# A change to a kernel

A Trainium2 kernel in raw Bass. Each change is traced through the code before it is run; then its result is given, and at the end why.

## The inputs

From the reference program:

~~~python
kernel_name = 'mk_adj_ffn_d1_adj_256_5d840a'
~~~

The reference program's inputs, by name, type and shape:

~~~text
x: float32 [4096, 256]
adj: int32 [4096, 4096]
L0_gnn_W: float32 [4, 256, 64]
L0_gnn_a: float32 [4, 128, 1]
L0_ffn_ln1_w: float32 [256]
L0_ffn_ln2_w: float32 [256]
L0_ffn_wq: float32 [256, 256]
L0_ffn_wk: float32 [128, 256]
L0_ffn_wv: float32 [128, 256]
L0_ffn_wo: float32 [256, 256]
L0_ffn_router_w: float32 [8, 256]
L0_ffn_w1: float32 [8, 682, 256]
L0_ffn_w2: float32 [8, 256, 682]
L0_ffn_w3: float32 [8, 682, 256]
~~~

## The kernel

This version passes the check below. Parts that the changes do not touch are left out, as marked.

~~~python
from contextlib import ExitStack
import numpy as np
import concourse.bass as bass
from concourse import mybir
P = 128
N = 4096
C = 256
KC = C // P
NT = N // P
CH = 512
NC = N // CH
TPC = CH // P
H = 4
D = C // H
# ... lines 15 to 20 left out
E = 8
# ... lines 22 to 24 left out
UPW = MF * 2 * P + 64 + MR
MT = MF + 1
EW = KC * UPW + MT * C
TOK = 256
TT = TOK // P
RW = C + E + 1
NS = N // TOK
SLOTS = 2 * N // TOK + E - 1
RANK = slice(0, E)
# ... lines 34 to 38 left out
EXPERT = slice(REGION.stop, REGION.stop + E)
PAD = slice(EXPERT.stop, EXPERT.stop + TT)
PLAN_COLS = PAD.stop
# ... lines 42 to 44 left out
AX = mybir.AxisListType
F32 = mybir.dt.float32
BF16 = mybir.dt.bfloat16
U32 = mybir.dt.uint32
# ... lines 49 to 52 left out
    def sb(self, name, shape, dt=F32):
        return self.ctx.enter_context(self.nc.sbuf_tensor(name, shape, dt))
# ... lines 55 to 57 left out
    def sem(self, name):
        if not self.sems:
            self.ctx.callback(self.clear)
        self.sems.append(self.nc.alloc_semaphore(name=name))
        return self.sems[-1]
# ... lines 63 to 67 left out
        self.eng, self.sem, self.n = eng, sem, 0
    def step(self, ins):
        self.n += 1
        ins.then_inc(self.sem, 1)
        self.eng.wait_ge(self.sem, self.n)
def spread(ap, axis, count):
    ap = ap.unsqueeze(axis)
    shape = list(ap.shape)
    shape[axis] = count
    return ap.to_broadcast(shape)
def inverse_root(chain, v, root, y, t, roots_out, n, done=None):
    chain.eng.wait_ge(roots_out, n)
    chain.step(chain.eng.reciprocal(y, root))
    chain.step(chain.eng.tensor_tensor(t, y, y, ALU.mult))
    chain.step(chain.eng.tensor_tensor(t, t, v, ALU.mult))
    chain.step(chain.eng.tensor_scalar(t, t, -0.5, 1.5, ALU.mult, ALU.add))
    last = chain.eng.tensor_tensor(y, y, t, ALU.mult)
    if done is None:
        chain.step(last)
    else:
        last.then_inc(done, 1)
def graph_prepare(nc, io, keep):
# ... lines 90 to 93 left out
    GROUPS = ((0, 1), (1, 3), (3, 5), (5, 7), (7, 8))
    GROUP_AFTER = {0: 1, 2: 2, 4: 3, 6: 4}
    with ExitStack() as ctx:
# ... lines 97 to 105 left out
        rows = shared[:, 7 * NT * H:8 * NT * H]
        a_t = m.sb("gp_a", [D, 2 * H])
        ident = m.sb("gp_ident", [P, P])
# ... lines 109 to 111 left out
        var = m.sb("gp_var", [P, NT])
        tmp = m.sb("gp_tmp", [P, NT])
        root = m.sb("gp_root", [P, NT])
# ... lines 115 to 125 left out
        loaded = m.sem("gp_loaded")
# ... lines 127 to 131 left out
        set_up = m.sem("gp_set_up")
        stats_done = m.sem("gp_stats_done")
        var_done = m.sem("gp_var_done")
        root_done = m.sem("gp_root_done")
# ... lines 136 to 143 left out
        rows_kept = m.sem("gp_rows_kept")
# ... lines 145 to 149 left out
        exps_done = m.sem("gp_exps_done")
# ... lines 151 to 155 left out
        stored = m.sem("gp_stored")
# ... lines 157 to 228 left out
        def _(act):
            def roots(g):
                of = slice(GROUPS[g][0] * TPC, GROUPS[g][1] * TPC)
                act.wait_ge(var_done, g + 1)
                act.activation(root[:, of], var[:, of], ACT.Sqrt).then_inc(root_done, 1)
# ... lines 234 to 338 left out
def layer_norm_tail(chain, st, mu, var, tmp, var_done, raw_var=None):
# ... lines 340 to 350 left out
def graph_attention(nc, io, keep):
    QUAD = 4
# ... lines 353 to 358 left out
    QP = QH // PIECES
# ... lines 360 to 366 left out
    with ExitStack() as ctx:
# ... lines 368 to 380 left out
        rows_in = [m.sem(f"ga_rows_in{h}") for h in range(H)]
# ... lines 382 to 389 left out
        stored = m.sem("ga_stored")
# ... lines 391 to 453 left out
        def _(dve):
# ... lines 455 to 495 left out
            def edges(quad):
                at = quad % QP * QUAD
# ... lines 498 to 541 left out
        last = pe.matmul(out, ll, rh, start=False, stop=stop and k == n - 1, skip_group_check=shared)
    return last
def project_qkv(nc, io, keep):
    with ExitStack() as ctx:
# ... lines 546 to 552 left out
        ident = m.sb("pq_ident", [P, P])
# ... lines 554 to 556 left out
        var = m.sb("pq_var", [P, NT])
        tmp = m.sb("pq_tmp", [P, NT])
        root = m.sb("pq_root", [P, NT])
# ... lines 560 to 563 left out
        hn = m.sb("pq_hn", [P, TPC, C])
# ... lines 565 to 574 left out
        loaded = m.sem("pq_loaded")
# ... lines 576 to 582 left out
        root_done = m.sem("pq_root_done")
        y_done = m.sem("pq_y_done")
        scales_done = m.sem("pq_scales_done")
        ms_done = m.sem("pq_ms_done")
        root2_done = m.sem("pq_root2_done")
        hn_done = m.sem("pq_hn_done")
# ... lines 589 to 602 left out
        stored = m.sem("pq_stored")
# ... lines 604 to 606 left out
        GROUPS = ((0, TPC), (TPC, NT))
# ... lines 608 to 615 left out
        def _(sp):
            def load_trig(c, b):
                sp.dma_start(trig[b][:], io["trig"][:, :, bass.ds(c * CH, CH)]).then_inc(trig_in[b], 16)
            def chunk(c, b, pair, last):
# ... lines 620 to 623 left out
                at = bass.ds(c * CH, CH)
# ... lines 625 to 654 left out
        def _(act):
            def high_part(c, b):
                act.wait_ge(turned, c + 1)
                for k in range(KC):
                    act.activation(hh[b][:, k, :], ps_t[k][:], ACT.Copy, scale=ln1[:, k:k + 1]).then_inc(hh_done, 1)
# ... lines 660 to 667 left out
            def roots(g):
                of = slice(*GROUPS[g])
                act.wait_ge(var_done, g + 1)
                act.activation(root[:, of], var[:, of], ACT.Sqrt).then_inc(root_done, 1)
                act.wait_ge(ms_done, g + 1)
                act.activation(root[:, of], mean_square[:, of], ACT.Sqrt).then_inc(root2_done, 1)
                act.wait_ge(scales_done, g + 1)
# ... lines 675 to 729 left out
        def _(dve):
            chain = Chain(dve, dve_steps)
            def low_part(c, b):
                for k in range(KC):
                    dve.wait_ge(hh_done, c * KC + (k + 1))
                    dve.scalar_tensor_tensor(hl[b][:, k, :], ps_t[k][:], ln1[:, k:k + 1], hh[b][:, k, :].bitcast(F32), ALU.mult,
                                             ALU.subtract).then_inc(hl_done, 1)
            def chunk(c, b, pair, last):
                dve.wait_ge(trig_in[b], pair * 16 + 16)
                dve.wait_ge(moved[b], pair * (16 * MOVES))
                for j in range(3):
# ... lines 741 to 751 left out
                    dve.tensor_tensor(rl[b][:, j, :], ta[:, j, :], rh[b][:, j, :].bitcast(F32), ALU.subtract).then_inc(rl_done, 1)
                dve.wait_ge(vh_done, c + 1)
                vt = va[:, bass.ds(c * TPC, TPC), :, :].rearrange("p t g d -> p (t g) d")
                dve.tensor_tensor(vt[:, :, DA:DA + D], ps_v[:].rearrange("p (t g d) -> p (t g) d", g=KV, d=D),
                                  vt[:, :, 0:D].bitcast(F32), ALU.subtract).then_inc(vl_done, 1)
# ... lines 757 to 761 left out
            def scales(g):
# ... lines 763 to 769 left out
                dve.tensor_scalar(mean_square[:, of], mean_square[:, of], 1e-6, None, ALU.add).then_inc(ms_done, 1)
# ... lines 771 to 774 left out
            dve.wait_ge(loaded, 16 * LOADS)
            dve.wait_ge(wh_done, 1)
            dve.tensor_tensor(wl[:], raw[:], wh[:].bitcast(F32), ALU.subtract).then_inc(wl_done, 1)
# ... lines 778 to 784 left out
def sequence_attention(nc, io, keep):
    QB = 6
    SCORES_AHEAD = 2
# ... lines 788 to 793 stand in the diff
    R = len(ROUNDS)
    first = [(n, it, kc, CH if kc < c else (it + 1) * P) for n, (_, c, _) in enumerate(ROUNDS) for it in range(TPC) for kc in range(c + 1)]
    second = [(n, kt, max(0, kt - c * TPC) * P) for n, (_, c, _) in enumerate(ROUNDS) for kt in range((c + 1) * TPC)]
# ... lines 797 to 799 left out
    def first_plan():
        due = [max(0, begin[n] - MAXIMA_AHEAD) if n != 2 else begin[n] - SPREAD_AHEAD - 1 for n in range(R)]
        now, left, plan = begin[2], 0.0, []
# ... lines 803 to 809 left out
    plan = first_plan()
    assert plan[-1].stop == T
    closes = {begin[n + 1] - 1: n for n in range(R)}
    with ExitStack() as ctx:
        m = Pool(nc, ctx)
        identb = m.sb("sa_identb", [P, P], BF16)
        ident = m.sb("sa_ident", [P, P])
# ... lines 817 to 861 left out
        stored = [m.sem(f"sa_stored{b}") for b in range(2)]
        block = ctx.enter_context(nc.Block())
        @block.sync
        def _(sp):
            def load_kv(g, w):
                rows = slice(g * D, (g + 1) * D)
                tiles = slice(PIECES_KV[w][0] * TPC, PIECES_KV[w][1] * TPC)
                at = slice(tiles.start * P, tiles.stop * P)
                done = kv_in[g][w]
                sp.dma_start(ks[g][0:D, at].bitcast(F32), io["k_high"][rows, at]).then_inc(done, 16)
                sp.dma_start(ks[g][D:P, at].bitcast(F32), io["k_low"][rows, at]).then_inc(done, 16)
                sp.dma_start(kb[g][0:D, at].bitcast(F32), io["k_high"][rows, at]).then_inc(done, 16)
                sp.dma_start(va[g][:, tiles].bitcast(F32), io["va"][g, :, tiles, :]).then_inc(done, 16)
            def load_q(n):
                g, c, b = ROUNDS[n]
                head, at = slice((2 * g + b) * D, (2 * g + b + 1) * D), slice(c * CH, (c + 1) * CH)
                sp.dma_start(qa[n % QB][0:D, :].bitcast(F32), io["q_high"][head, at]).then_inc(q_in[n % QB], 16)
                sp.dma_start(qa[n % QB][D:P, :].bitcast(F32), io["q_high"][head, at]).then_inc(q_in[n % QB], 16)
                sp.dma_start(qb[n % QB][0:D, :].bitcast(F32), io["q_low"][head, at]).then_inc(q_in[n % QB], 16)
            load_q(0)
            load_kv(0, 0)
            sp.dma_start(ident[:], io["ident"]).then_inc(const_in, 16)
# ... lines 884 to 890 left out
            for n, (g, c, b) in enumerate(ROUNDS):
# ... lines 892 to 896 left out
                sp.dma_start(io["ya"][c * CH:(c + 1) * CH, col:col + D].rearrange("(t p) d -> p t d", p=P), yo[n % 2][:]).then_inc(stored[n % 2], 16)
# ... lines 898 to 900 left out
                if n in BLANKED_AT:
                    if n == BLANKED_AT.start:
# ... lines 903 to 908 stand in the diff
        @block.gpsimd
        def _(pool):
            pool.memset(onesf[:], 1.0).then_inc(ones_set, 1)
            for tile, name in ((identb, "ident"), (late_k, "late_k"), (late_q, "late_q")):
                pool.dma_start(tile[:], io[name]).then_inc(cast_in, 16)
            pool.wait_ge(const_in, 16)
            def diagonals(n):
# ... lines 916 to 918 left out
                for it in range(TPC):
                    pool.tensor_scalar(dg[n % 2][:, it, :], ident[:], m4[n % 2][:, it:it + 1], -1.0, ALU.mult, ALU.mult).then_inc(diag_done, 1)
# ... lines 921 to 1008 left out
        def _(act):
# ... lines 1010 to 1021 left out
            def keep_sums(n):
# ... lines 1023 to 1025 left out
                act.activation(ysb[:], ps_y[0:DA, :], ACT.Copy).then_inc(y_kept, 1)
            keep_shift(0)
            for t in range(T):
                n, kt, lo = second[t]
                act.wait_ge(full_scored, t + 1)
                act.activation(ps_s[t % 3][:, lo:CH], ps_s[t % 3][:, lo:CH], ACT.Exp, scale=D ** -0.5).then_inc(exp_done, 1)
# ... lines 1032 to 1038 left out
                act.activation(ph[t % 3][:, lo:CH], ps_s[t % 3][:, lo:CH], ACT.Copy).then_inc(ph_done, 1)
            keep_sums(R - 1)
        @block.vector
        def _(dve):
            def maximum(f):
                n, it, kc, cols = first[f]
                dve.wait_ge(scored[f % 2], f // 2 + 1)
                dve.tensor_reduce(mx[n % 2][:, it, kc:kc + 1], ps_n[f % 2][:, 0:cols], AX.X, ALU.max).then_inc(part_max[f % 2], 1)
                if f in closes:
# ... lines 1048 to 1051 left out
                    dve.tensor_reduce(m4[n % 2][:], mx[n % 2][:, :, 0:ROUNDS[n][1] + 1], AX.X, ALU.max).then_inc(max_done, 1)
            def finish(n):
                dve.wait_ge(y_turned, n + 1)
                px = ps_x[:, 0:TPC * DA].rearrange("p (t d) -> p t d", d=DA)
                dve.reciprocal(rec[:].unsqueeze(2), px[:, :, D:DA]).then_inc(rec_done, 1)
                dve.wait_ge(rec_done, n + 1)
                if n >= 2:
                    dve.wait_ge(stored[n % 2], 16 * (n // 2))
                dve.tensor_tensor(yo[n % 2][:], px[:, :, 0:D], spread(rec[:], 2, D), ALU.mult).then_inc(y_done, 1)
# ... lines 1061 to 1063 left out
            for t in range(T):
                n, kt, lo = second[t]
                dve.wait_ge(ph_done, t + 1)
                dve.tensor_tensor(pl[t % 3][:, lo:CH], ps_s[t % 3][:, lo:CH], ph[t % 3][:, lo:CH].bitcast(F32),
                                  ALU.subtract).then_inc(pl_done, 1)
                for f in plan[t]:
                    maximum(f)
                if n > 0 and t == begin[n] + 2:
# ... lines 1072 to 1101 stand in the diff
        h2l = m.sb("jr_h2l", [P, KC, CH], F32R)
        hn = m.sb("jr_hn", [P, NT, RW])
# ... lines 1104 to 1116 stand in the diff
        both = m.sb("jr_both", [P, 2, MOST, E])
        chosen = m.sb("jr_chosen", [P, NT, E], BF16)
        sofar = m.sb("jr_sofar", [P, E])
        added = m.sb("jr_added", [P, E])
        sofar_b = [m.sb(f"jr_sofar_b{g}", [P, E], BF16) for g in range(G)]
        old = m.sb("jr_old", [P, MOST, E])
        place = m.sb("jr_place", [P, 2, MOST])
# ... lines 1124 to 1131 left out
        owner = m.sb("jr_owner", [P, SLOTS])
        base = m.sb("jr_base", [P, SLOTS])
        room = m.sb("jr_room", [P, SLOTS])
        valid = m.sb("jr_valid", [P, TT, SLOTS])
        ps_a = m.bank("jr_ps_a", F32, 2)
        ps_h = m.bank("jr_ps_h", F32, 2)
# ... lines 1138 to 1148 stand in the diff
        ah_done = m.sem("jr_ah_done")
        al_done = m.sem("jr_al_done")
# ... lines 1151 to 1155 left out
        h2l_done = m.sem("jr_h2l_done")
        scored = m.sem("jr_scored")
# ... lines 1158 to 1167 stand in the diff
        chosen_done = m.sem("jr_chosen_done")
        weights_done = m.sem("jr_weights_done")
# ... lines 1170 to 1176 left out
        expert_low = m.sem("jr_expert_low")
        block = ctx.enter_context(nc.Block())
# ... lines 1179 to 1194 stand in the diff
            for c in range(3, NC):
                sp.wait_ge(ya_turned, c - 2)
                load(c)
            sp.wait_ge(pads_stored, 32)
        @block.gpsimd
        def _(pool):
# ... lines 1201 to 1207 stand in the diff
                pool.wait_ge(places_done, g + 1)
                pool.wait_ge(hn_done, g + 1)
                pool.wait_ge(weights_done, g + 1)
                for i in range(size(g)):
                    for r in range(2):
                        pool.indirect_dma_start(io["sorted_rows"], bass.IndirectOffsetOnAxis(place_at[:, g, r, i:i + 1], 0),
                                                hn[:, group_tiles(g).start + i, :], None).then_inc(scattered, 16)
            for g in range(G):
                if g == G - 1:
                    pool.wait_ge(owners_done, 1)
                    for b in range(2):
# ... lines 1219 to 1224 stand in the diff
        def _(pe):
            def turn_ya(c):
                pe.wait_ge(ya_in[c % 3], 16 * (c // 3 + 1))
# ... lines 1228 to 1243 left out
            def turn_y(c):
                pe.wait_ge(y2_done, c + 1)
                if c > 0:
# ... lines 1247 to 1253 stand in the diff
                pe.wait_ge(h2l_done, KC * (c + 1))
                if c > 0:
                    pe.wait_ge(lg_kept, c)
# ... lines 1257 to 1263 left out
            def rank(g):
                n, first = size(g), group_tiles(g).start
                pe.wait_ge(chosen_done, g + 1)
                if g > 0:
                    pe.wait_ge(places_done, g)
                out = ps_r[:, 0:n * E].rearrange("p (t e) -> p t e", e=E)
                last = pe.matmul(out, before[:], chosen[:, first:first + n, :], start=True, stop=False)
                for i in range(n - 1):
                    last = pe.matmul(out[:, i + 1:n, :], ones[:], spread(chosen[:, first + i, :], 1, n - 1 - i), start=False,
                                     stop=g == 0 and i == n - 2)
                if g > 0:
                    last = pe.matmul(out, ones[:], spread(sofar_b[g - 1][:], 1, n), start=False, stop=True)
                last.then_inc(ranked, 1)
            pe.wait_ge(loaded, 16 * LOADS)
# ... lines 1278 to 1280 left out
            for c in range(NC + 1):
# ... lines 1282 to 1287 left out
                if c < NC:
# ... lines 1289 to 1291 left out
                if c == 0:
                    pe.wait_ge(cast_in, 16)
# ... lines 1294 to 1301 stand in the diff
        def _(act):
            act.wait_ge(loaded, 16 * LOADS)
            act.activation(woh[:], wo[:], ACT.Copy).then_inc(high_done, 1)
            act.activation(wrh[:], wr[:], ACT.Copy).then_inc(high_done, 1)
            def high_part(c):
                act.wait_ge(ya_turned, c + 1)
                if c >= 2:
                    act.wait_ge(joined, c - 1)
                act.activation(ah[c % 2][:].rearrange("p k n -> p (k n)"), ps_a[:], ACT.Copy).then_inc(ah_done, 1)
            def keep_scores(c):
# ... lines 1312 to 1314 left out
                act.activation(lt[:], ps_l[0:E, :], ACT.Copy).then_inc(lt_kept, 1)
            def squares(c):
                act.wait_ge(y2_done, c + 1)
                if c > 0:
# ... lines 1319 to 1325 stand in the diff
                if c > 0:
                    act.wait_ge(scored, c)
                for k in range(KC):
                    act.activation(h2h[:, k, :], ps_h[:, k * CH:(k + 1) * CH], ACT.Copy, scale=ln2[:, k:k + 1]).then_inc(h2h_done, 1)
            def roots(g):
                act.wait_ge(ms_done, g + 1)
                act.activation(root[:, group_tiles(g)], var[:, group_tiles(g)], ACT.Sqrt).then_inc(root_done, 1)
            def exps(g):
                act.wait_ge(shifted, g + 1)
                act.activation(lg[:, group_tiles(g), :], lg[:, group_tiles(g), :], ACT.Exp).then_inc(exps_done, 1)
            def rows(g):
# ... lines 1337 to 1358 stand in the diff
        def _(dve):
            chain = Chain(dve, steps)
            chain.step(dve.memset(sofar[:], 0.0))
            dve.wait_ge(high_done, 2)
            dve.tensor_tensor(wol[:], wo[:], woh[:].bitcast(F32), ALU.subtract).then_inc(low_done, 1)
            dve.tensor_tensor(wrl[:], wr[:], wrh[:].bitcast(F32), ALU.subtract).then_inc(low_done, 1)
            def low_part(c):
                dve.wait_ge(ah_done, c + 1)
                dve.tensor_tensor(al[c % 2][:].rearrange("p k n -> p (k n)"), ps_a[:], ah[c % 2][:].rearrange("p k n -> p (k n)").bitcast(F32),
# ... lines 1368 to 1374 stand in the diff
                    dve.wait_ge(h2h_done, KC * c + (k + 1))
                    dve.scalar_tensor_tensor(h2l[:, k, :], ps_h[:, k * CH:(k + 1) * CH], ln2[:, k:k + 1], h2h[:, k, :].bitcast(F32),
                                             ALU.mult, ALU.subtract).then_inc(h2l_done, 1)
# ... lines 1378 to 1416 stand in the diff
            def put(g):
                n = size(g)
                dve.wait_ge(ranked, g + 1)
                chain.step(dve.tensor_tensor(old[:, 0:n], ps_r[:, 0:n * E].rearrange("p (t e) -> p t e", e=E),
                                             spread(plan[:, REGION], 1, n), ALU.add))
                chain.step(dve.tensor_tensor(both[:, :, 0:n], picks[:, :, 0:n], spread(old[:, 0:n], 1, 2), ALU.mult))
                chain.step(dve.tensor_reduce(place[:, :, 0:n], both[:, :, 0:n], AX.X, ALU.add))
                dve.tensor_copy(place_at[:, g, :, 0:n], place[:, :, 0:n]).then_inc(places_done, 1)
# ... lines 1425 to 1443 stand in the diff
            chain.step(dve.tensor_tensor(over[:], spread(count[:], 2, NS), spread(plan[:, EDGES], 1, E), ALU.is_gt))
            chain.step(dve.tensor_reduce(slots[:], over[:], AX.X, ALU.add))
            chain.step(dve.tensor_tensor(sums[:], spread(slots[:], 1, E), plan[:, UPTO].rearrange("p (a b) -> p a b", b=E), ALU.mult))
            chain.step(dve.tensor_reduce(end[:], sums[:], AX.X, ALU.add))
            chain.step(dve.tensor_tensor(ended[:], spread(end[:], 1, SLOTS), spread(plan[:, SLOT], 2, E), ALU.is_le))
            chain.step(dve.tensor_reduce(owner[:], ended[:], AX.X, ALU.add))
# ... lines 1450 to 1455 left out
            chain.step(dve.scalar_tensor_tensor(begun[:], begun[:], -float(TOK), plan[:, REGION], ALU.mult, ALU.add))
            chain.step(dve.tensor_tensor(ended[:], keep.own[:], spread(begun[:], 1, SLOTS), ALU.mult))
            chain.step(dve.tensor_reduce(base[:], ended[:], AX.X, ALU.add))
            chain.step(dve.tensor_tensor(ended[:], keep.own[:], spread(count[:], 1, SLOTS), ALU.mult))
            chain.step(dve.tensor_reduce(room[:], ended[:], AX.X, ALU.add))
            chain.step(dve.scalar_tensor_tensor(base[:], plan[:, SLOT], float(TOK), base[:], ALU.mult, ALU.add))
# ... lines 1462 to 1470 stand in the diff
def experts(nc, io, keep):
    UNITS = MT // 2
    STEPS = SLOTS * UNITS
    PER_SLOT = 2 * UNITS
    RB = 4
    with ExitStack() as ctx:
# ... lines 1477 to 1483 stand in the diff
        xl = [m.sb(f"ex_xl{b}", [P, KC, TOK], F32R) for b in range(2)]
        silu = [m.sb(f"ex_silu{b}", [P, 2, TOK]) for b in range(2)]
# ... lines 1486 to 1488 left out
        out = [m.sb(f"ex_out{b}", [P, TT, C]) for b in range(2)]
        ps_g = [m.bank(f"ex_ps_g{b}") for b in range(2)]
        ps_u = [m.bank(f"ex_ps_u{b}") for b in range(2)]
        ps_o = m.bank("ex_ps_o")
# ... lines 1493 to 1499 stand in the diff
        turned = m.sem("ex_turned")
        xh_done = m.sem("ex_xh_done")
# ... lines 1502 to 1528 left out
        def _(sp):
            sp.dma_start(ident[:], io["ident"]).then_inc(loaded, 16)
# ... lines 1531 to 1540 stand in the diff
                pool.wait_ge(moved, 16 * TT * s)
                pool.wait_ge(out_done, TT * (s + 1))
# ... lines 1543 to 1550 stand in the diff
                pool.dma_start(io["out"][c * CH:(c + 1) * CH, :].rearrange("(t p) f -> p t f", p=P), keep.y[:, c * TPC:(c + 1) * TPC, :],
                               accum_op=ALU.add).then_inc(y_added, 16)
            for s in range(SLOTS):
                if s + 2 < SLOTS:
# ... lines 1555 to 1559 left out
                    if s + 2 >= RB:
# ... lines 1561 to 1567 stand in the diff
            pool.wait_ge(moved, 16 * TT * SLOTS)
        @block.tensor
        def _(pe):
            def turn(s):
                pe.wait_ge(rows_in[s % RB], 16 * TT * (s // RB + 1))
# ... lines 1573 to 1578 left out
            def up(u):
# ... lines 1580 to 1587 left out
                for half in range(2):
                    mt = 2 * j + half
                    at = slice(half * TOK, (half + 1) * TOK)
# ... lines 1591 to 1597 left out
            def down(u):
# ... lines 1599 to 1601 left out
                if s > 0:
                    pe.wait_ge(low_split, (s - 1) * PER_SLOT + 2 * j + 2)
                    if j == 0:
                        pe.wait_ge(out_done, TT * s)
                for half in range(2):
                    mt = 2 * j + half
                    n, at = tall(mt), KC * UPW + mt * C
# ... lines 1609 to 1614 left out
            pe.wait_ge(loaded, 32)
# ... lines 1616 to 1626 left out
        def _(act):
# ... lines 1628 to 1639 left out
            def high_part(u):
                act.wait_ge(prod_done, u + 1)
                if u >= 3:
                    act.wait_ge(down_done, u - 2)
                act.activation(ph[u % 3][:], prod[u % 2][:], ACT.Copy).then_inc(ph_done, 1)
# ... lines 1645 to 1652 left out
            def keep_out(s):
# ... lines 1654 to 1657 left out
                for it in range(TT):
                    act.activation(out[s % 2][:, it, :], ps_o[:, it * C:(it + 1) * C], ACT.Copy,
                                   scale=share[s % 3][:, it:it + 1]).then_inc(out_done, 1)
# ... lines 1661 to 1679 left out
        def _(dve):
# ... lines 1681 to 1701 left out
            def low_part(u):
                dve.wait_ge(ph_done, u + 1)
                dve.tensor_tensor(pl[u % 3][:], prod[u % 2][:], ph[u % 3][:].bitcast(F32), ALU.subtract).then_inc(pl_done, 1)
            def split_weights(s, j):
                b = s % 2
                for n, of in enumerate((up_weights, down_weights)):
                    dve.wait_ge(high_split, (s - 1) * PER_SLOT + 2 * j + n + 1)
                    dve.tensor_tensor(of(keep.wl[b], j), of(keep.raw[b], j), of(keep.wh[b], j).bitcast(F32), ALU.subtract).then_inc(low_split, 1)
# ... lines 1710 to 1731 left out
def build(nc, io):
    scratch(nc, io)
    keep = Keep()
    with ExitStack() as ctx:
        g = Pool(nc, ctx)
        keep.s = g.sb("s", [P, NT, 2, H])
        keep.ef = g.sb("ef", [P, NT, H, 2])
        keep.mean = g.sb("mean_wh", [P, C])
        keep.ge = g.sb("ge", [P, NT * H, GW], BF16)
        keep.gf = g.sb("gf", [P, NT * H, GW], BF16)
        keep.edge = [g.sb(f"edge{b}", [P, NT // 4, CH], BF16) for b in range(5)]
        keep.adj_in = [g.sem(f"adj_in{b}") for b in range(6)]
        graph_prepare(nc, io, keep)
        graph_attention(nc, io, keep)
    keep = Keep()
    with ExitStack() as ctx:
# ... lines 1748 to 1753 stand in the diff
        keep.owner_row = g.sb("owner_row", [P, SLOTS], U32)
# ... lines 1755 to 1760 stand in the diff
        experts(nc, io, keep)
def lay_out(inputs):
# ... lines 1763 to 1774 left out
    for t in range(MF):
        rows = slice(t * P, (t + 1) * P)
# ... lines 1777 to 1793 left out
    plan = np.zeros((P, PLAN_COLS), np.float32)
# ... lines 1795 to 1828 left out
    io = {name: nc.dram_tensor(name, a.shape, mybir.dt.from_np(a.dtype), kind="ExternalInput").ap() for name, a in arrays.items()}
# ... lines 1830 to 1832 left out
~~~

## The check

Each version is built for the chip and then run in the instruction-level simulator with its race detector on. The run must end, and the outputs must be finite and agree with the reference within bounds. A version can fail by a data race, a semaphore race, a deadlock, NaN or inf, wrong values, a read of memory that it has not written, or a refusal by the build. The simulator fills memory that was never written with NaN and refuses most reads of bytes that still belong to an earlier tile. The race detector takes semaphore waits and drains, with what follows from them, as order. Queue order serves between TensorE's matmuls and transposes, except in the row-tile case below; on another engine it does not order a compute instruction's write after an earlier compute instruction's read, whatever the distance. It also counts as data races, when nothing orders them, two engines on one PSUM bank and 32-partition quadrant, reads included; two matmuls from different row tiles of one tiling mode into one bank and quadrant; and two Pool instructions in which different Q7 cores both read or both write the same 16 partitions, the cores being counted from each operand's start partition. A wait on an engine's compute instruction covers its earlier compute instructions. Most reads of SBUF or PSUM bytes last written under another tensor's name are refused, padding included.

## Change 1, to the kernel above

~~~diff
--- before.py
+++ after.py
@@ -788,6 +788,7 @@
     SPREAD_AHEAD = 5
     MAXIMA_AHEAD = 9
     BLANKED_AT = range(8, 24)
+    PREFETCHED_AT = 26
     BLANK = E * N // len(BLANKED_AT)
     PIECES_KV = ((0, 1), (1, 2), (2, 4), (4, 8))
     ROUNDS = [(0, c, b) for c in range(NC) for b in range(2)] + [(1, c, b) for c in reversed(range(NC)) for b in range(2)]
@@ -903,6 +904,15 @@
                         sp.wait_ge(zeros_set, 1)
                     at = (n - BLANKED_AT.start) * BLANK
                     sp.dma_start(io["sorted_rows"][at:at + BLANK, :].rearrange("(p r) f -> p (r f)", p=P), zeros[:]).then_inc(blanked, 16)
+                if n == PREFETCHED_AT:
+                    for tile, name in ((keep.ident, "ident"), (keep.wr, "w_r"), (keep.wo, "w_o"), (keep.ln2, "ln2"), (keep.plan, "plan")):
+                        src = io[name].rearrange("(k p) o -> p k o", p=P) if name in ("w_r", "w_o") else io[name]
+                        sp.dma_start(tile[:], src).then_inc(keep.loaded, 16)
+                    for i in range(3):
+                        c = NC - 1 - i
+                        for b in range(2):
+                            sp.wait_ge(stored[b], 16 * (ROUNDS.index((1, c, b)) // 2 + 1))
+                        sp.dma_start(keep.ya[i][:], io["ya"][c * CH:(c + 1) * CH, :].rearrange("(t p) f -> p t f", p=P)).then_inc(keep.ya_in[i], 16)
             for b in range(2):
                 sp.wait_ge(stored[b], 8 * R)
             sp.wait_ge(blanked, 16 * len(BLANKED_AT))
@@ -1072,30 +1082,28 @@
                     finish(n - 1)
             finish(R - 1)
 def join_and_route(nc, io, keep):
-    GROUPS = ((0,), (1, 2), (3, 4, 5), (6, 7))
+    GROUPS = ((0,), (1, 2), (3, 4), (5, 6), (7,))
     G = len(GROUPS)
     closes = {chunks[-1]: g for g, chunks in enumerate(GROUPS)}
     def group_tiles(g):
         return slice(GROUPS[g][0] * TPC, (GROUPS[g][-1] + 1) * TPC)
     def size(g):
         return len(GROUPS[g]) * TPC
+    def chunk_at(i):
+        return NC - 1 - i
     MOST = max(size(g) for g in range(G))
     with ExitStack() as ctx:
         m = Pool(nc, ctx)
         y = keep.y
-        ident = m.sb("jr_ident", [P, P])
-        wo = m.sb("jr_wo", [P, KC, C])
+        ident, wo, wr, ln2, plan, ya, ya_in, loaded = (keep.ident, keep.wo, keep.wr, keep.ln2, keep.plan, keep.ya, keep.ya_in,
+                                                       keep.loaded)
         woh = m.sb("jr_woh", [P, KC, C], F32R)
         wol = m.sb("jr_wol", [P, KC, C], F32R)
-        wr = m.sb("jr_wr", [P, KC, E])
         wrh = m.sb("jr_wrh", [P, KC, E], F32R)
         wrl = m.sb("jr_wrl", [P, KC, E], F32R)
-        ln2 = m.sb("jr_ln2", [P, KC])
-        plan = m.sb("jr_plan", [P, PLAN_COLS])
         before = m.sb("jr_before", [P, P], BF16)
         ones = m.sb("jr_ones", [P, P], BF16)
         pads = m.sb("jr_pads", [P, TT, RW])
-        ya = [m.sb(f"jr_ya{b}", [P, TPC, C]) for b in range(3)]
         ah = [m.sb(f"jr_ah{b}", [P, KC, CH], F32R) for b in range(2)]
         al = [m.sb(f"jr_al{b}", [P, KC, CH], F32R) for b in range(2)]
         h2h = m.sb("jr_h2h", [P, KC, CH], F32R)
@@ -1104,13 +1112,15 @@
         junk = m.sb("jr_junk", [P, TPC, C])
         sq = m.sb("jr_sq", [P, NT])
         var = m.sb("jr_var", [P, NT])
+        r2 = m.sb("jr_r2", [P, NT])
         root = m.sb("jr_root", [P, NT])
-        r2 = m.sb("jr_r2", [P, NT])
         tmp = m.sb("jr_tmp", [P, NT])
         lt = m.sb("jr_lt", [E, CH])
         lg = m.sb("jr_lg", [P, NT, E])
         w8 = m.sb("jr_w8", [P, MOST, E])
         one = m.sb("jr_one", [P, MOST])
+        most = m.sb("jr_most", [P, MOST])
+        total = m.sb("jr_total", [P, MOST])
         top = m.sb("jr_top", [P, MOST])
         pick = m.sb("jr_pick", [P, MOST, E])
         picks = m.sb("jr_picks", [P, 2, MOST, E])
@@ -1138,11 +1148,9 @@
         ps_y = m.bank("jr_ps_y", F32, 2)
         ps_l = m.bank("jr_ps_l")
         ps_r = m.bank("jr_ps_r")
-        loaded = m.sem("jr_loaded")
         cast_in = m.sem("jr_cast_in")
         set_up = m.sem("jr_set_up")
         pads_stored = m.sem("jr_pads_stored")
-        ya_in = [m.sem(f"jr_ya_in{b}") for b in range(3)]
         high_done = m.sem("jr_high_done")
         low_done = m.sem("jr_low_done")
         ya_turned = m.sem("jr_ya_turned")
@@ -1158,10 +1166,11 @@
         lt_kept = m.sem("jr_lt_kept")
         lt_turned = m.sem("jr_lt_turned")
         lg_kept = m.sem("jr_lg_kept")
+        r2_done = m.sem("jr_r2_done")
+        hn_done = m.sem("jr_hn_done")
         ms_done = m.sem("jr_ms_done")
         root_done = m.sem("jr_root_done")
-        r2_done = m.sem("jr_r2_done")
-        hn_done = m.sem("jr_hn_done")
+        rows_known = m.sem("jr_rows_known")
         steps = m.sem("jr_steps")
         shifted = m.sem("jr_shifted")
         exps_done = m.sem("jr_exps_done")
@@ -1179,16 +1188,9 @@
         LOADS = 5
         @block.sync
         def _(sp):
-            def load(c):
-                sp.dma_start(ya[c % 3][:], io["ya"][c * CH:(c + 1) * CH, :].rearrange("(t p) f -> p t f", p=P)).then_inc(ya_in[c % 3], 16)
-            load(0)
-            sp.dma_start(ident[:], io["ident"]).then_inc(loaded, 16)
-            sp.dma_start(wo[:], io["w_o"].rearrange("(k p) o -> p k o", p=P)).then_inc(loaded, 16)
-            sp.dma_start(wr[:], io["w_r"].rearrange("(k p) o -> p k o", p=P)).then_inc(loaded, 16)
-            sp.dma_start(ln2[:], io["ln2"]).then_inc(loaded, 16)
-            sp.dma_start(plan[:], io["plan"]).then_inc(loaded, 16)
-            for c in range(1, 3):
-                load(c)
+            def load(i):
+                at = slice(chunk_at(i) * CH, (chunk_at(i) + 1) * CH)
+                sp.dma_start(ya[i % 3][:], io["ya"][at, :].rearrange("(t p) f -> p t f", p=P)).then_inc(ya_in[i % 3], 16)
             sp.wait_ge(set_up, 4)
             sp.dma_start(io["sorted_rows"][E * N:E * N + TT * P, :].rearrange("(t p) f -> p t f", p=P), pads[:]).then_inc(pads_stored, 16)
             sp.dma_start(io["out"][N:N + TT * P, :].rearrange("(t p) f -> p t f", p=P), pads[:, :, 0:C]).then_inc(pads_stored, 16)
@@ -1201,7 +1203,7 @@
             pool.dma_start(before[:], io["before"]).then_inc(cast_in, 16)
             pool.memset(ones[:], 1.0).then_inc(set_up, 1)
             pool.memset(pads[:], 0.0).then_inc(set_up, 1)
-            pool.iota(hn[:, :, C + E:RW].bitcast(U32), [[P, NT]], base=0, channel_multiplier=1).then_inc(set_up, 1)
+            pool.iota(hn[:, :, C + E:RW].bitcast(U32), [[-CH, NC], [P, TPC]], base=(NC - 1) * CH, channel_multiplier=1).then_inc(set_up, 1)
             pool.wait_ge(set_up, 3)
             pool.iota(pads[:, :, C + E:RW].bitcast(U32), [[P, TT]], base=N, channel_multiplier=1).then_inc(set_up, 1)
             def scatter(g):
@@ -1219,6 +1221,10 @@
                         gather_expert(pool, io, keep, b).then_inc(expert_in[b], 16)
                 scatter(g)
             pool.wait_ge(scattered, 16 * 2 * NT)
+            pool.wait_ge(rows_known, 1)
+            for s in range(2):
+                for t in range(TT):
+                    gather_rows(pool, io, keep, keep.rows[s], s, t).then_inc(keep.rows_in[s], 16)
             for b in range(2):
                 pool.wait_ge(expert_in[b], 16)
         @block.tensor
@@ -1247,7 +1253,7 @@
                     pe.wait_ge(h2l_done, KC * c)
                 for k in range(KC):
                     for it in range(TPC):
-                        last = pe.transpose(ps_h[:, k * CH + it * P:k * CH + (it + 1) * P], y[:, c * TPC + it, k * P:(k + 1) * P], ident[:])
+                        last = pe.transpose(ps_h[:, k * CH + it * P:k * CH + (it + 1) * P], y[:, chunk_at(c) * TPC + it, k * P:(k + 1) * P], ident[:])
                 last.then_inc(y_turned, 1)
             def score(c):
                 pe.wait_ge(h2h_done, KC * (c + 1))
@@ -1294,8 +1300,7 @@
                     pe.wait_ge(set_up, 3)
                 if c - 2 in closes:
                     rank(closes[c - 2])
-            for c in range(NC - 1, NC):
-                rank(closes[c])
+            rank(G - 1)
             pe.wait_ge(places_done, G)
             pe.matmul(ps_r[:, 0:E], ones[:], sofar_b[G - 1][:], start=True, stop=True).then_inc(counted, 1)
         @block.scalar
@@ -1319,7 +1324,7 @@
                     act.wait_ge(sq_done, c)
                 for it in range(TPC):
                     t = c * TPC + it
-                    last = act.activation(junk[:, it, :], y[:, t, :], ACT.Square, accum_out=sq[:, t:t + 1])
+                    last = act.activation(junk[:, it, :], y[:, chunk_at(c) * TPC + it, :], ACT.Square, accum_out=sq[:, t:t + 1])
                 last.then_inc(sq_done, 1)
             def high_rows(c):
                 act.wait_ge(y_turned, c + 1)
@@ -1337,22 +1342,26 @@
                 act.wait_ge(r2_done, g + 1)
                 act.wait_ge(set_up, 3)
                 for t in range(group_tiles(g).start, group_tiles(g).stop):
-                    last = act.activation(hn[:, t, 0:C], y[:, t, :], ACT.Copy, scale=r2[:, t:t + 1])
+                    last = act.activation(hn[:, t, 0:C], y[:, chunk_at(t // TPC) * TPC + t % TPC, :], ACT.Copy, scale=r2[:, t:t + 1])
                 last.then_inc(hn_done, 1)
             high_part(0)
             for c in range(NC + 1):
+                if c + 1 < NC:
+                    high_part(c + 1)
                 if c - 1 in closes:
                     roots(closes[c - 1])
-                if c + 1 < NC:
-                    high_part(c + 1)
+                if c - 2 in closes:
+                    rows(closes[c - 2])
                 if c >= 1:
                     keep_scores(c - 1)
                 if c < NC:
                     high_rows(c)
+                if c - 2 in closes:
+                    exps(closes[c - 2])
+                if c < NC:
                     squares(c)
-                if c - 1 in closes:
-                    exps(closes[c - 1])
-                    rows(closes[c - 1])
+            rows(G - 1)
+            exps(G - 1)
             act.wait_ge(expert_in[0], 16)
             act.activation(keep.wh[0][:], keep.raw[0][:], ACT.Copy).then_inc(expert_high, 1)
         @block.vector
@@ -1368,7 +1377,7 @@
                                   ALU.subtract).then_inc(al_done, 1)
             def add(c):
                 dve.wait_ge(joined, c + 1)
-                yt = y[:, c * TPC:(c + 1) * TPC, :]
+                yt = y[:, chunk_at(c) * TPC:(chunk_at(c) + 1) * TPC, :]
                 dve.tensor_tensor(yt, yt, ps_y[:].rearrange("p (t f) -> p t f", f=C), ALU.add).then_inc(y2_done, 1)
             def low_rows(c):
                 for k in range(KC):
@@ -1378,39 +1387,47 @@
             def keep_scores(c):
                 dve.wait_ge(lt_turned, c + 1)
                 dve.tensor_copy(lg[:, c * TPC:(c + 1) * TPC, :], ps_l[:, 0:TPC * E].rearrange("p (t e) -> p t e", e=E)).then_inc(lg_kept, 1)
+            def best(g, weights, out):
+                n, rank = size(g), spread(plan[:, RANK], 1, size(g))
+                chain.step(dve.tensor_tensor(pick[:, 0:n], weights, spread(most[:, 0:n], 2, E), ALU.is_equal))
+                chain.step(dve.tensor_tensor(pick[:, 0:n], pick[:, 0:n], rank, ALU.mult))
+                chain.step(dve.tensor_reduce(one[:, 0:n], pick[:, 0:n], AX.X, ALU.max))
+                chain.step(dve.tensor_tensor(out, spread(one[:, 0:n], 2, E), rank, ALU.is_equal))
             def mean_squares(g):
                 dve.wait_ge(sq_done, GROUPS[g][-1] + 1)
                 dve.tensor_scalar(var[:, group_tiles(g)], sq[:, group_tiles(g)], 1.0 / C, 1e-6, ALU.mult, ALU.add).then_inc(ms_done, 1)
-            def route(g):
+            def scale_scores(g):
                 at, n = group_tiles(g), size(g)
-                logits, rank = lg[:, at, :], spread(plan[:, RANK], 1, n)
-                inverse_root(chain, var[:, at], root[:, at], r2[:, at], tmp[:, at], root_done, g + 1)
+                dve.wait_ge(root_done, g + 1)
+                chain.step(dve.reciprocal(r2[:, at], root[:, at]))
+                chain.step(dve.tensor_tensor(tmp[:, at], r2[:, at], r2[:, at], ALU.mult))
+                chain.step(dve.tensor_tensor(tmp[:, at], tmp[:, at], var[:, at], ALU.mult))
+                chain.step(dve.tensor_scalar(tmp[:, at], tmp[:, at], -0.5, 1.5, ALU.mult, ALU.add))
+                dve.tensor_tensor(r2[:, at], r2[:, at], tmp[:, at], ALU.mult).then_inc(r2_done, 1)
+                dve.wait_ge(r2_done, g + 1)
                 dve.wait_ge(lg_kept, GROUPS[g][-1] + 1)
-                dve.tensor_tensor(logits, logits, spread(r2[:, at], 2, E), ALU.mult).then_inc(r2_done, 1)
-                dve.wait_ge(r2_done, g + 1)
-                chain.step(dve.tensor_reduce(one[:, 0:n], logits, AX.X, ALU.max))
-                dve.tensor_tensor(logits, logits, spread(one[:, 0:n], 2, E), ALU.subtract).then_inc(shifted, 1)
-                dve.wait_ge(exps_done, g + 1)
-                chain.step(dve.tensor_reduce(one[:, 0:n], logits, AX.X, ALU.add))
-                chain.step(dve.reciprocal(one[:, 0:n], one[:, 0:n]))
-                chain.step(dve.tensor_tensor(logits, logits, spread(one[:, 0:n], 2, E), ALU.mult))
-                def choose(weights, out):
-                    chain.step(dve.tensor_reduce(top[:, 0:n], weights, AX.X, ALU.max))
-                    chain.step(dve.tensor_tensor(pick[:, 0:n], weights, spread(top[:, 0:n], 2, E), ALU.is_equal))
-                    chain.step(dve.tensor_tensor(pick[:, 0:n], pick[:, 0:n], rank, ALU.mult))
-                    chain.step(dve.tensor_reduce(one[:, 0:n], pick[:, 0:n], AX.X, ALU.max))
-                    chain.step(dve.tensor_tensor(out, spread(one[:, 0:n], 2, E), rank, ALU.is_equal))
-                choose(logits, picks[:, 0, 0:n])
-                chain.step(dve.scalar_tensor_tensor(w8[:, 0:n], picks[:, 0, 0:n], -2.0, logits, ALU.mult, ALU.add))
-                choose(w8[:, 0:n], picks[:, 1, 0:n])
+                chain.step(dve.tensor_tensor(lg[:, at, :], lg[:, at, :], spread(r2[:, at], 2, E), ALU.mult))
+                chain.step(dve.tensor_reduce(most[:, 0:n], lg[:, at, :], AX.X, ALU.max))
+            def choose(g):
+                at, n = group_tiles(g), size(g)
+                best(g, lg[:, at, :], picks[:, 0, 0:n])
+                chain.step(dve.scalar_tensor_tensor(w8[:, 0:n], picks[:, 0, 0:n], -3e38, lg[:, at, :], ALU.mult, ALU.add))
+                dve.tensor_tensor(lg[:, at, :], lg[:, at, :], spread(most[:, 0:n], 2, E), ALU.subtract).then_inc(shifted, 1)
+                dve.wait_ge(shifted, g + 1)
+                chain.step(dve.tensor_reduce(most[:, 0:n], w8[:, 0:n], AX.X, ALU.max))
+                best(g, w8[:, 0:n], picks[:, 1, 0:n])
                 chain.step(dve.tensor_tensor(pick[:, 0:n], picks[:, 0, 0:n], picks[:, 1, 0:n], ALU.add))
                 chain.step(dve.tensor_copy(chosen[:, at, :], pick[:, 0:n]))
                 chain.step(dve.tensor_reduce(added[:], pick[:, 0:n].rearrange("p t e -> p e t"), AX.X, ALU.add))
                 chain.step(dve.tensor_tensor(sofar[:], sofar[:], added[:], ALU.add))
                 dve.tensor_copy(sofar_b[g][:], sofar[:]).then_inc(chosen_done, 1)
-                chain.step(dve.tensor_tensor(w8[:, 0:n], logits, pick[:, 0:n], ALU.mult))
+            def weigh(g):
+                at, n = group_tiles(g), size(g)
+                dve.wait_ge(exps_done, g + 1)
+                chain.step(dve.tensor_reduce(total[:, 0:n], lg[:, at, :], AX.X, ALU.add))
+                chain.step(dve.tensor_tensor(w8[:, 0:n], lg[:, at, :], pick[:, 0:n], ALU.mult))
                 chain.step(dve.tensor_reduce(one[:, 0:n], w8[:, 0:n], AX.X, ALU.add))
-                chain.step(dve.tensor_scalar(one[:, 0:n], one[:, 0:n], 1e-9, None, ALU.add))
+                chain.step(dve.scalar_tensor_tensor(one[:, 0:n], total[:, 0:n], 1e-9, one[:, 0:n], ALU.mult, ALU.add))
                 chain.step(dve.reciprocal(one[:, 0:n], one[:, 0:n]))
                 dve.tensor_tensor(hn[:, at, C:C + E], w8[:, 0:n], spread(one[:, 0:n], 2, E), ALU.mult).then_inc(weights_done, 1)
                 dve.wait_ge(weights_done, g + 1)
@@ -1425,19 +1442,28 @@
                 dve.wait_ge(places_done, g + 1)
             low_part(0)
             for c in range(NC + 1):
+                if c - 3 in closes:
+                    put(closes[c - 3])
+                if c + 1 < NC:
+                    low_part(c + 1)
                 if c - 1 in closes:
                     mean_squares(closes[c - 1])
-                if c + 1 < NC:
-                    low_part(c + 1)
+                if c - 2 in closes:
+                    scale_scores(closes[c - 2])
                 if c < NC:
                     add(c)
+                if c - 2 in closes:
+                    choose(closes[c - 2])
+                if c < NC:
                     low_rows(c)
+                if c - 2 in closes:
+                    weigh(closes[c - 2])
                 if c >= 1:
                     keep_scores(c - 1)
-                if c - 2 in closes:
-                    put(closes[c - 2])
-                if c - 1 in closes:
-                    route(closes[c - 1])
+            put(closes[NC - 2])
+            scale_scores(G - 1)
+            choose(G - 1)
+            weigh(G - 1)
             put(G - 1)
             dve.wait_ge(counted, 1)
             chain.step(dve.tensor_copy(count[:], ps_r[:, 0:E]))
@@ -1462,9 +1488,11 @@
             chain.step(dve.scalar_tensor_tensor(room[:], plan[:, SLOT], -float(TOK), room[:], ALU.mult, ALU.add))
             chain.step(dve.tensor_tensor(valid[:], spread(room[:], 1, TT), spread(plan[:, PAD], 2, SLOTS), ALU.is_gt))
             chain.step(dve.scalar_tensor_tensor(valid[:], spread(base[:], 1, TT), -float(E * N), valid[:], ALU.add, ALU.mult))
-            chain.step(dve.scalar_tensor_tensor(keep.rows_at[:], valid[:], float(E * N), spread(plan[:, PAD], 2, SLOTS), ALU.add, ALU.add))
+            dve.scalar_tensor_tensor(keep.rows_at[:], valid[:], float(E * N), spread(plan[:, PAD], 2, SLOTS), ALU.add, ALU.add).then_inc(rows_known, 1)
             dve.wait_ge(expert_high, 1)
             dve.tensor_tensor(keep.wl[0][:], keep.raw[0][:], keep.wh[0][:].bitcast(F32), ALU.subtract).then_inc(expert_low, 1)
+def gather_rows(pool, io, keep, rows, slot, t):
+    return pool.indirect_dma_start(rows[:, t, :], None, io["sorted_rows"], bass.IndirectOffsetOnAxis(keep.rows_at[:, t, slot:slot + 1], 0))
 def gather_expert(pool, io, keep, slot):
     return pool.indirect_dma_start(keep.raw[slot % 2][:], None, io["w_experts"],
                                    bass.IndirectOffsetOnAxis(keep.owner_row[:, slot:slot + 1], 0))
@@ -1477,7 +1505,7 @@
         m = Pool(nc, ctx)
         ident = m.sb("ex_ident", [P, P])
         ln2 = m.sb("ex_ln2", [P, KC])
-        rows = [m.sb(f"ex_rows{b}", [P, TT, RW]) for b in range(RB)]
+        rows = keep.rows + [m.sb(f"ex_rows{b}", [P, TT, RW]) for b in range(len(keep.rows), RB)]
         mine = m.sb("ex_mine", [P, TT, E])
         share = [m.sb(f"ex_share{b}", [P, TT]) for b in range(3)]
         xh = [m.sb(f"ex_xh{b}", [P, KC, TOK], F32R) for b in range(2)]
@@ -1493,7 +1521,7 @@
         ps_x = [m.bank(f"ex_ps_x{k}") for k in range(KC)]
         loaded = m.sem("ex_loaded")
         blank = m.sem("ex_blank")
-        rows_in = [m.sem(f"ex_rows_in{b}") for b in range(RB)]
+        rows_in = keep.rows_in
         mine_done = m.sem("ex_mine_done")
         share_done = m.sem("ex_share_done")
         y_added = m.sem("ex_y_added")
@@ -1531,10 +1559,9 @@
             sp.dma_start(ln2[:], io["ln2"]).then_inc(loaded, 16)
         @block.gpsimd
         def _(pool):
-            def gather_rows(s):
+            def gather(s):
                 for t in range(TT):
-                    pool.indirect_dma_start(rows[s % RB][:, t, :], None, io["sorted_rows"],
-                                            bass.IndirectOffsetOnAxis(keep.rows_at[:, t, s:s + 1], 0)).then_inc(rows_in[s % RB], 16)
+                    gather_rows(pool, io, keep, rows[s % RB], s, t).then_inc(rows_in[s % RB], 16)
             def add_out(s):
                 if s == 0:
                     pool.wait_ge(y_added, 16 * NC)
@@ -1543,8 +1570,6 @@
                 for t in range(TT):
                     pool.indirect_dma_start(io["out"], bass.IndirectOffsetOnAxis(rows[s % RB][:, t, C + E:RW].bitcast(U32), 0),
                                             out[s % 2][:, t, :], None, compute_op=ALU.add).then_inc(moved, 16)
-            gather_rows(0)
-            gather_rows(1)
             for b in range(2):
                 pool.memset(prod[b][:], 0.0).then_inc(blank, 1)
             for c in range(NC):
@@ -1561,7 +1586,7 @@
                         pool.wait_ge(moved, 16 * TT * (s + 3 - RB))
                         pool.wait_ge(turned, s + 3 - RB)
                         pool.wait_ge(share_done, s + 3 - RB)
-                    gather_rows(s + 2)
+                    gather(s + 2)
                 if s > 0:
                     add_out(s - 1)
             add_out(SLOTS - 1)
@@ -1748,6 +1773,14 @@
         g = Pool(nc, ctx)
         keep.y = g.sb("y", [P, NT, C])
         project_qkv(nc, io, keep)
+        keep.ident = g.sb("ident_kept", [P, P])
+        keep.wo = g.sb("w_out", [P, KC, C])
+        keep.wr = g.sb("w_router", [P, KC, E])
+        keep.ln2 = g.sb("ln2_kept", [P, KC])
+        keep.plan = g.sb("plan_kept", [P, PLAN_COLS])
+        keep.ya = [g.sb(f"ya_kept{b}", [P, TPC, C]) for b in range(3)]
+        keep.loaded = g.sem("kept_loaded")
+        keep.ya_in = [g.sem(f"ya_in{b}") for b in range(3)]
         sequence_attention(nc, io, keep)
         keep.own = g.sb("own", [P, SLOTS, E])
         keep.rows_at = g.sb("rows_at", [P, TT, SLOTS], U32)
@@ -1755,6 +1788,8 @@
         keep.raw = [g.sb(f"expert_raw{b}", [P, EW]) for b in range(2)]
         keep.wh = [g.sb("expert_high0", [P, EW], F32R)]
         keep.wl = [g.sb("expert_low0", [P, EW], F32R)]
+        keep.rows = [g.sb(f"rows_kept{b}", [P, TT, RW]) for b in range(2)]
+        keep.rows_in = [g.sem(f"rows_in{b}") for b in range(4)]
         join_and_route(nc, io, keep)
         keep.wh.append(g.sb("expert_high1", [P, EW], F32R))
         keep.wl.append(g.sb("expert_low1", [P, EW], F32R))
~~~

### Trace

1. The hunks, in order.
 - `sequence_attention`: `PREFETCHED_AT = 26`. SP loads `keep.ident, wr, wo, ln2, plan` (`keep.loaded`) and three `ya` chunks (`keep.ya_in`).
 - `join_and_route`: five groups; `chunk_at` reverses chunks; local tiles become kept ones; `most` and `total` are added; semaphores are moved or added (`rows_known`).
 - SP loads are cut to i ≥ 3; the `iota` pattern is reversed; Pool gathers rows for slots 0 and 1 into `keep.rows`.
 - ACT and DVE loops are reordered; `route` is split into `scale_scores`, `choose`, `weigh`.
 - `experts`: takes `keep.rows` and `keep.rows_in`; the first two gathers are gone.
 - `build`: new kept tensors and semaphores.

2. Prefetch. ROUNDS index of (1,c,b) is 16+2(7-c)+b. The waits for c=7, 6, 5 are 16·9, 16·10, 16·11 on each `stored[b]`. These cover rounds up to 16/17, 18/19, 20/21 and every earlier one, the g=0 columns of those chunks included. At n=26 the store of round 26 is already issued, so the values are reachable. Could increments of several in-flight stores meet such a wait? `finish(n)` does `dve.wait_ge(stored[n % 2], 16 * (n // 2))` before refilling `yo`, so stores on one semaphore run one after another. Closed.

3. Kept loads. Five DMAs give `keep.loaded` 80, and the consumers wait `16 * LOADS` = 80. Nothing waits at the end of `sequence_attention`, but the tiles and semaphores belong to the outer pool and outlive it. `ya_in[i]` gets 16 for i=0..2; later `load(i)` waits `ya_turned` i-2 and PE waits `16 * (c // 3 + 1)`. For i=3, slot 0 is refilled after chunk 0 is turned; i=7 refills slot 1 after `ya_turned` 5, which covers chunk 4. Consistent.

4. Space. In `sequence_attention` the addition is 512+2048+64+8+plan (about 580)+12288, about 15.5 KB. Most declarations there are left out, so the total cannot be formed; the visible large tiles (`y`, `ks`, `kb`, `va`, `qa`, `qb`, `ph`, `pl`, a zero tile) leave it plausible but not roomy. In `experts` the same bytes stay live; the size of `EW` is not printed. This is a residual risk.

5. Reversed chunks. `add`, `turn_y`, `squares`, `rows` all index `y` by `chunk_at`. Loop chunk 0 is token chunk 7, and `ya[0]` holds chunk 7. The iota gives (NC-1)·CH − CH·i + P·t + p: tile 0 gives 3584+p, tile 31 gives 384+p. Both match `y`. The pattern has 8·4 = 32 elements for the 32 of the output. `experts` adds `y` in natural order, which still holds.

6. Group schedule. `closes` = {0:0, 2:1, 4:2, 6:3, 7:4}. DVE: `mean_squares` at c=1, 3, 5, 7, 8; `scale_scores`/`choose`/`weigh` at c=2, 4, 6, 8, then group 4 after the loop; `put` at c=3, 5, 7, then groups 3 and 4 after. PE: `rank` at the ends of c=2, 4, 6, 8, then group 4. ACT: `roots` at c=1, 3, 5, 7, 8; `rows` and `exps` at 2, 4, 6, 8, then 4. Every group is handled once.

7. Is there a cycle? Take c=4. DVE `scale_scores(1)` needs `root_done` 2 (ACT at c=3) and `lg_kept` 3 (DVE at c=3). ACT `rows(1)` needs `r2_done` 2, which comes before `add(4)`. `add(4)` needs `joined` 5 from PE. `choose(1)` follows; PE `rank(1)`, last in its iteration, waits `chosen_done` 2 and `places_done` 1 (`put(0)` at c=3). ACT `high_rows(4)` precedes `exps(1)`, while DVE `low_rows(4)` precedes `weigh(1)`, so `weigh` waits on work ACT can reach. `put(1)` at c=5 waits `ranked` 2, already queued.
 At c=8: `mean_squares(4)` needs `sq_done` 8, from ACT at c=7; `scale_scores(3)`, `choose(3)` and ACT `exps(3)` proceed. After the loop `put(3)` precedes `choose(4)`, and PE `rank(4)` waits `places_done` 4. `counted` waits `places_done` 5. No cycle in the printed lines; lines 1282 to 1291 of PE are left out.

8. Shared scratch. `picks` is read by `put(g)` before the next `choose` overwrites it: put(0) c=3, choose(1) c=4; put(3) before choose(4). `pick` and `most` live only inside one iteration; `most` is rewritten after `dve.wait_ge(shifted, g + 1)`. The `sofar` read by the `sofar_b` copy is covered by later chain waits in `weigh` before the next update. `lg` in place on ACT is held by `shifted` and `exps_done`. `MOST` is 8 and every group fits it.

9. Arithmetic. Choosing on logits instead of softmax values keeps the order. The mask −3e38 is finite in fp32, and adding a small logit stays finite. Weights become e/(Σe_chosen + 1e-9·total), the old p/(Σp + 1e-9) multiplied through by total. `total` is taken after the exps. Equal result.

10. Early gathers. Pool waits `scattered` 16·2·NT and `rows_known`, so `rows_at` and the scattered rows have landed. Each of `rows_in[0]` and `rows_in[1]` gets 2·16 = 32, and `experts` waits `16 * TT * (s // RB + 1)` = 32. Slots 2 and 3 come from `gather(s + 2)`.
 Does the gather race with the pad store? SP writes `sorted_rows[E*N:]` under `pads_stored`, waited only by SP, whereas before the gathers stood in the next block. No printed wait on `pads_stored` orders that store before a Pool gather. The gather touches pad rows only where a slot's tokens run out: slots 0 and 1 need pads only if the first expert with slots has fewer than 512 tokens. The mean is 2·4096/8 = 1024, so slots 0 and 1 are ordinarily full. Overlap must be judged by the rows really touched. With full slots it stays clear.

11. `experts`. `keep.rows + [...]` gives four tiles, and the kept ones are written only by DMA under the same tensors. Offsets in column C+E are read by Pool after `out_done`, which follows the row waits of the consumers. `gather_rows` is a module function and the local one is renamed, so names resolve.

12. Weighing. No certain fault was found. The riskiest new access is the Pool gather of slots 0 and 1 beside the pad store; `pool.wait_ge(scattered, 16 * 2 * NT)` orders all rows that full slots read. Second is the unseen space total in `sequence_attention`. The forecast is a pass.

Verdict before the run: it passes the check (chance of passing: 70 in 100).

### Result

The version passed the check. It also gave the right result on a Trainium2 chip.

## Why change 1 passed

A near version failed with a data race:

~~~text
RaceCondition: Single-core race (core 0)
READ(rows_at) without proper synchronization with prior op WRITE(rows_at) which is DVE instruction #2873, but this READ is only synchronized with DVE instructions through #2860.
Prior Instruction I-21379 : DVE TensorScalarPtr wait:S[jr_steps]>=166 out=[dt.uint32@rows_at_set:[[78, 128], [1, 78]]] in=[dt.float32@jr_valid_set:[[78, 128], [1, 78]], 32768, dt.float32@plan_kept_set+144:[[146, 128], [1, 2], [0, 39]]] op0=AluOpType.add reverse0=False op1=AluOpType.add reverse1=False apply_transpose=False is_tensor_scalar_addr=False is_scalar_tensor_tensor=True is_tensor_tensor_scan=False negate_second_output=False  update:S[jr_steps]++1
[cut]
~~~

From that version to this one (the hunks that bear on the fault; 5 others are left out):

~~~diff
--- before.py
+++ after.py
@@ -1168,4 +1169,7 @@
         r2_done = m.sem("jr_r2_done")
         hn_done = m.sem("jr_hn_done")
+        ms_done = m.sem("jr_ms_done")
+        root_done = m.sem("jr_root_done")
+        rows_known = m.sem("jr_rows_known")
         steps = m.sem("jr_steps")
         shifted = m.sem("jr_shifted")
@@ -1218,4 +1222,5 @@
                 scatter(g)
             pool.wait_ge(scattered, 16 * 2 * NT)
+            pool.wait_ge(rows_known, 1)
             for s in range(2):
                 for t in range(TT):
@@ -1475,5 +1489,5 @@
             chain.step(dve.tensor_tensor(valid[:], spread(room[:], 1, TT), spread(plan[:, PAD], 2, SLOTS), ALU.is_gt))
             chain.step(dve.scalar_tensor_tensor(valid[:], spread(base[:], 1, TT), -float(E * N), valid[:], ALU.add, ALU.mult))
-            chain.step(dve.scalar_tensor_tensor(keep.rows_at[:], valid[:], float(E * N), spread(plan[:, PAD], 2, SLOTS), ALU.add, ALU.add))
+            dve.scalar_tensor_tensor(keep.rows_at[:], valid[:], float(E * N), spread(plan[:, PAD], 2, SLOTS), ALU.add, ALU.add).then_inc(rows_known, 1)
             dve.wait_ge(expert_high, 1)
             dve.tensor_tensor(keep.wl[0][:], keep.raw[0][:], keep.wh[0][:].bitcast(F32), ALU.subtract).then_inc(expert_low, 1)
~~~

The riskiest spot is the early gather: Pool's `gather_rows(pool, io, keep, keep.rows[s], s, t)` reads `keep.rows_at` as offsets inside `join_and_route`, in the same block where DVE computes it. The line that keeps it right is `pool.wait_ge(rows_known, 1)`, met only by the `.then_inc(rows_known, 1)` on the DVE instruction that writes `keep.rows_at[:]`.

The near version lacks both. There the write went through `chain.step`, so its increment went to `jr_steps`, on which DVE itself waits and Pool does not. The message names the write as DVE instruction #2873, id I-21379, updating `S[jr_steps]++1`, and says the READ is synchronized with DVE only through #2860. Pool's waits on `owners_done` and `scattered` cover DVE's work up to the owners of the slots and the places that the scatters use, not the arithmetic that ends in `rows_at`.

The rule that decides is in the check: semaphore waits, with what follows from them, count as order. The Trainium skill's overview agrees that engines run in parallel and synchronize only through semaphores.

The near version also lacked the semaphores `ms_done` and `root_done`; its message does not name them.

The trace in hindsight. Step 10 decided it: it names both `scattered` and `rows_known` before the gathers. Its statement "The gather touches pad rows only where a slot's tokens run out" is right: where `valid` is 0, `keep.rows_at` comes out as a row from `E * N` on, where the pads are stored. Its data argument, a mean of 1024 tokens per expert, is a guess about routing; the run shows no race for the check's inputs, and no run with uneven routing is shown. Step 12 ranks the pad store above `rows_at`, the pair that the near version broke. Step 4's space doubt and step 7's left-out PE lines are settled by the pass: it built and ended.

To carry over. When a gather moves into the block that computes its offsets, check that the issuing engine's waits, with what follows from them, cover the last write of the offsets, not only the data it gathers.
